# A change to a kernel

A Trainium2 kernel in raw Bass. Each change is traced through the code before it is run; then its result is given, and at the end why.

## The inputs

The reference program's inputs, by name, type and shape:

~~~text
x: float32 [3125, 256]
src: int32 [103125]
dst: int32 [103125]
edge_attr_8: float32 [103125, 8]
edge_weight: float32 [103125]
L0_gnn_Wq: float32 [256, 256]
L0_gnn_Wk: float32 [256, 256]
L0_gnn_Wv: float32 [256, 256]
L0_gnn_Wo: float32 [256, 256]
L0_ffn_router_w1: float32 [256, 128]
L0_ffn_router_b1: float32 [128]
L0_ffn_router_w2: float32 [128, 6]
L0_ffn_router_b2: float32 [6]
L0_ffn_expert_w1: float32 [6, 256, 256]
L0_ffn_expert_b1: float32 [6, 256]
L0_ffn_expert_w2: float32 [6, 256, 256]
L0_ffn_expert_b2: float32 [6, 256]
L0_ffn_expert_w3: float32 [6, 256, 256]
L0_ffn_expert_b3: float32 [6, 256]
L1_gnn_weight: float32 [256, 256]
L1_gnn_attn_l: float32 [4, 64]
L1_gnn_attn_r: float32 [4, 64]
L1_ffn_Wr: float32 [256, 8]
L1_ffn_br: float32 [8]
L1_ffn_W1: float32 [8, 256, 256]
L1_ffn_b1: float32 [8, 256]
L1_ffn_g1: float32 [8, 256]
L1_ffn_be1: float32 [8, 256]
L1_ffn_m1: float32 [8, 256]
L1_ffn_v1: float32 [8, 256]
L1_ffn_W2: float32 [8, 256, 256]
L1_ffn_b2: float32 [8, 256]
L1_ffn_g2: float32 [8, 256]
L1_ffn_be2: float32 [8, 256]
L1_ffn_m2: float32 [8, 256]
L1_ffn_v2: float32 [8, 256]
L1_ffn_Wo: float32 [8, 256, 256]
L1_ffn_bo: float32 [8, 256]
L2_gnn_W: float32 [2, 128, 256]
L2_gnn_b: float32 [2, 128]
L2_gnn_a: float32 [2, 256]
L2_ffn_weight: float32 [256, 256]
L2_ffn_bias: float32 [256]
L3_gnn_W: float32 [256, 256]
L3_gnn_b: float32 [256]
L3_ffn_gamma: float32 [256]
L3_ffn_beta: float32 [256]
L3_ffn_Wr: float32 [256, 8]
L3_ffn_br: float32 [8]
L3_ffn_W1: float32 [8, 256, 512]
L3_ffn_b1: float32 [8, 512]
L3_ffn_W2: float32 [8, 512, 256]
L3_ffn_b2: float32 [8, 256]
~~~

## The kernel

This version passes the check below. Parts that the changes do not touch are left out, as marked.

~~~python
import concourse.bass as bass
from concourse import mybir
from contextlib import ExitStack
fp32 = mybir.dt.float32
i32 = mybir.dt.int32
bf16 = mybir.dt.bfloat16
ALU = mybir.AluOpType
ACT = mybir.ActivationFunctionType
AX = mybir.AxisListType
P = 128
N = 3125
F = 256
E = 103125
TILES = -(-N // P)
NP = TILES * P
GROUP = 5
GROUPS = TILES // GROUP
# ... lines 18 to 22 left out
    def sb(self, name, shape, dt=fp32):
        return self.ctx.enter_context(self.nc.sbuf_tensor(f"{self.name}_{name}", shape, dt))
# ... lines 25 to 31 left out
        self.nc.all_engine_barrier()
def rows(dram, g, n):
    return dram[bass.ds(g * n, n), :].rearrange("(t p) d -> p t d", p=P)
def across(vector, n):
    return vector.rearrange("(a n) -> a n", a=1).to_broadcast([P, n])
# ... lines 37 to 43 stand in the diff
    own_res = res_dram is not None and res_dram is not a_dram
    with ExitStack() as ctx:
        s = Scope(nc, ctx, name)
        ident = s.sb("ident", [P, P])
        w = s.sb("w", [P, 2, row])
        bias = s.sb("bias", [P, row]) if bias_dram is not None else None
        dotv = [s.sb(f"dotv{i}", [P, F]) for i in range(len(dots))]
# ... lines 51 to 56 stand in the diff
        epsb = s.sb("epsb", [P, 1])
        xn = [s.sb(f"xn{v}", [P, GROUP, F]) for v in range(2)]
        xT = [s.sb(f"xT{v}", [P, GROUP, 2, P]) for v in range(2)]
        prod = s.sb("prod", [P, F]) if dots else None
        og = [s.sb(f"og{v}", [P, GROUP, row]) for v in range(2)] if rows_to is None else None
        tp = s.ps("tp", [P, 3 * 512])
        po = [s.ps(f"po{i}", [P, 1024]) for i in range(2)]
        if numbers is not None:
# ... lines 65 to 68 left out
        parts = [(v, n0, n1) for v in range(2) for n0, n1 in ((0, 3 * P), (3 * P, GROUP * P))] if numbers is not None else []
# ... lines 70 to 76 left out
        std_ready = s.sem("std_ready")
        xn_ready = s.sem("xn_ready")
# ... lines 79 to 83 left out
        n_const = 1 + len(w_drams) + (bias is not None) + len(dots)
        add_more, vector_group = beside(s) if beside else (None, None)
        gather_rows, normalize_group = normalize(s, a_loaded) if normalize else (None, None)
        def tiles_of(g):
            return slice(g * GROUP, (g + 1) * GROUP)
        with nc.Block() as block:
            @block.sync
            def _(sp):
# ... lines 92 to 103 left out
                if bias is not None:
                    sp.dma_start(bias[:, 0:nout], across(bias_dram, nout)).then_inc(const_loaded, 16)
# ... lines 106 to 122 left out
                if ahead:
                    sp.wait_ge(ahead_loaded, 16 * len(ahead))
            @block.gpsimd
            def _(pool):
                pool.memset(epsb[:], EPS).then_inc(eps_set, 1)
# ... lines 128 to 132 left out
            def _(act):
                def read_numbers(g, i0, i1):
                    for i, (v, n0, n1) in list(enumerate(parts))[i0:i1]:
                        act.wait_ge(number_made, g * len(parts) + i + 1)
                        act.activation(numbers[:, v, g * GROUP * P + n0:g * GROUP * P + n1], p_number[:, 0:n1 - n0],
                                       ACT.Identity, bias=bias[:, nout + v:nout + v + 1]).then_inc(number_read, 1)
                def deviation(g):
                    if g < GROUPS and not normalize:
                        act.wait_ge(var_ready, g + 1)
                        act.activation(std[:], mv[:, :, 1], ACT.Sqrt, bias=epsb[:, 0:1]).then_inc(std_ready, 1)
# ... lines 143 to 158 left out
            def _(pe):
                def turn(g):
                    pe.wait_ge(xn_ready, g + 1)
# ... lines 162 to 177 left out
                def spread_number(g, i):
# ... lines 179 to 181 left out
                    if g * len(parts) + i:
                        pe.wait_ge(number_read, g * len(parts) + i)
# ... lines 184 to 204 left out
            def _(dve):
# ... lines 206 to 229 left out
                def scale(g):
                    if g >= 2:
                        dve.wait_ge(turned, g - 1)
                    if normalize:
                        normalize_group(dve, g, xn[g % 2], xn_ready)
                        return
                    dve.wait_ge(std_ready, g + 1)
                    dve.reciprocal(rstd[:], std[:])
                    dve.drain()
                    for t in range(GROUP):
                        last = dve.tensor_scalar(xn[g % 2][:, t, :], a[:, g * GROUP + t, :], mv[:, t, 0:1], rstd[:, t:t + 1],
                                                 ALU.subtract, ALU.mult)
                    last.then_inc(xn_ready, 1)
                def take(g, t):
                    at = g * GROUP + t
                    dve.wait_ge(product_ready, at + 1)
                    if t == 0 and g >= 2 and rows_to is None:
                        dve.wait_ge(stored[g % 2], 16 * len(out_drams) * (g // 2))
                    src, to = po[at % 2][:, 0:row], og[g % 2][:, t, :] if rows_to is None else rows_to[:, at, :]
                    if bias is None and res is not None and res_dram is not None:
                        dve.tensor_tensor(to, src, res[:, at, :], ALU.add).then_inc(tile_out, 1)
                    elif bias is None:
                        dve.tensor_copy(to, src).then_inc(tile_out, 1)
                    elif res_dram is not None:
                        dve.tensor_tensor(to, src, bias[:], ALU.add)
                        dve.drain()
                        dve.tensor_tensor(to, to, res[:, at, :], ALU.add).then_inc(tile_out, 1)
                    else:
                        dve.tensor_tensor(to, src, bias[:], ALU.add).then_inc(tile_out, 1)
                def prepare(g):
# ... lines 260 to 284 stand in the diff
    MB = H // P
    halves = [(0, 3), (3, GROUP)]
    banks = [(0, 2), (2, 4), (4, 5)]
    BANKS = len(banks)
    OUT = Ex * BANKS
    HID = Ex * 2 * 2 * MB
    TURN = 256
    MIXED_AT, SCALED_AT, ROUTED_FROM, CHOSEN_AT = 0, 1, 3, 6
    with ExitStack() as ctx:
        s = Scope(nc, ctx, name)
        ident = s.sb("ident", [P, P])
        wa = s.sb("wa", [P, Ex, 2, H])
        wb = s.sb("wb", [P, Ex, 2, F])
        wc = s.sb("wc", [P, Ex, 2, F])
        bc = s.sb("bc", [Ex, F])
        rw = s.sb("rw", [P, 2, Ex])
        rb = s.sb("rb", [P, Ex])
        hb = [s.sb(f"hb{i}", [P, Ex, MB]) for i in range(2)]
        hs = [s.sb(f"hs{i}", [P, Ex, MB]) for i in range(2)]
        bn = [[s.sb(f"bn{i}{j}", [P, Ex, MB]) for j in range(4)] for i in range(2)]
        epsb = s.sb("epsb", [P, 2])
# ... lines 306 to 315 left out
        xn = s.sb("xn", [P, GROUP, F])
# ... lines 317 to 341 left out
        std_ready = s.sem("std_ready")
        xn_ready = s.sem("xn_ready")
# ... lines 344 to 360 left out
        loads = [(ident[:], ident_dram), (rw[:], router[0].rearrange("(k p) n -> p k n", p=P)), (rb[:], across(router[1], Ex))]
# ... lines 362 to 370 left out
        with nc.Block() as block:
            @block.sync
            def _(sp):
# ... lines 374 to 378 left out
                for e in range(Ex):
                    for to, of in ((wa, w1), (wb, w2), (wc, w3)):
                        sp.dma_start(to[:, e], of[e].rearrange("(k p) n -> p k n", p=P)).then_inc(weights_loaded[e], 16)
                    if e == 0:
                        sp.dma_start(bc[:], b3).then_inc(bias_loaded, 16)
# ... lines 384 to 398 left out
            def _(act):
                def deviation(g):
                    act.wait_ge(var_ready, g + 1)
                    act.activation(std[:], mv[:, :, 1], ACT.Sqrt, bias=epsb[:, 0:1]).then_inc(std_ready, 1)
# ... lines 403 to 409 left out
                def hidden(g, e, layer):
                    j = HID * g + made(e, layer, 0) - MB
                    for t0, t1 in halves:
                        for m in range(MB):
                            act.wait_ge(hidden_product, j + 1)
                            act.activation((h1, h2)[layer][:, m, t0 * P:t1 * P], pA[:, j % 4, 0:(t1 - t0) * P],
                                           hidden_act[layer][0], bias=hb[layer][:, e, m:m + 1],
                                           scale=hs[layer][:, e, m:m + 1]).then_inc(hidden_ready, 1)
# ... lines 418 to 425 left out
                for b in bn:
                    act.activation(b[3][:], b[3][:], ACT.Sqrt, bias=epsb[:, 1:2]).then_inc(bn_std, 1)
                exponentials(0)
                act.wait_ge(bn_ready, 1)
                for g in range(GROUPS):
                    for e in range(Ex):
                        for layer in range(2):
                            hidden(g, e, layer)
                            step = (e - ROUTED_FROM) * 2 + layer
# ... lines 435 to 442 left out
            def _(pe):
                def turn(i):
                    if i % GROUP == 0:
                        pe.wait_ge(xn_ready, i // GROUP + 1)
# ... lines 447 to 501 left out
                pe.wait_ge(const_loaded, 16 * len(loads))
# ... lines 503 to 507 left out
                for g in range(GROUPS):
                    for e in range(Ex):
                        if g == 0:
                            pe.wait_ge(weights_loaded[e], 48)
                        for layer in range(2):
                            products(g, e, layer)
                            step = (e - ROUTED_FROM) * 2 + layer
# ... lines 515 to 523 left out
            def _(dve):
# ... lines 525 to 557 left out
                def norm(g):
                    for t in range(GROUP):
                        dve.bn_stats(stats[:, t, :], x[g % 2][:, t, :])
                    dve.drain()
                    for t in range(GROUP):
                        last = dve.bn_aggr(mv[:, t, :], stats[:, t, :])
                    last.then_inc(var_ready, 1)
                    dve.wait_ge(std_ready, g + 1)
                    dve.reciprocal(rstd[:], std[:])
                    dve.drain()
                    if g:
                        dve.wait_ge(turned, GROUP * g)
                    for t in range(GROUP):
                        last = dve.tensor_scalar(xn[:, t, :], x[g % 2][:, t, :], mv[:, t, 0:1], rstd[:, t:t + 1],
                                                 ALU.subtract, ALU.mult)
                    last.then_inc(xn_ready, 1)
                    dve.drain()
                def choose(g):
# ... lines 576 to 582 left out
                    dve.tensor_tensor(z2[:], z[:], wide(top), ALU.subtract).then_inc(shifted, 1)
# ... lines 584 to 616 left out
                dve.tensor_tensor(score[:], score[:], by_tile(mix_top[:]), ALU.subtract).then_inc(mix_shifted, 1)
# ... lines 618 to 626 left out
                dve.wait_ge(const_loaded, 16 * len(loads))
                fold_features()
                choose(0)
                for g in range(GROUPS):
                    add_base(g)
                    for e in range(Ex):
                        combine(g, e)
                        if g + 1 < GROUPS:
                            if e == MIXED_AT:
                                mix(g + 1)
                            if e == SCALED_AT:
                                norm(g + 1)
# ... lines 639 to 642 left out
SLABS = 3
ROW = F + 4
TARGET_ROW, CHOICE, AHEAD, SHARE = F, F + 1, F + 2, F + 3
def sparse_moe_phase(nc, name, ident_dram, before_dram, x_dram, out_dram, sorted_dram, router, gate, w1, act_1, b1,
                     w2, b2, w3, b3, inner_norm=None, slab=None, clear=None, kept=None, beside=None):
    Ex, _, H = w1.shape
    MB = H // P
    deep = w2 is not None
    KC = 2 if deep else MB
# ... lines 652 to 654 left out
    cuts = [0, 5, 10, 15, 20, 23, 25] if slab else [0, 5, 10, 15, 20, 25]
    parts = list(zip(cuts, cuts[1:]))
    PARTS = len(parts)
    norms = 2 if inner_norm else 1
    exps = 2 if gate == "softmax_top2_softmax" else 1
# ... lines 660 to 666 stand in the diff
            wa = s.sb("wa", [P, Ex, 2, H])
            wb = s.sb("wb", [P, Ex, 2, F]) if deep else None
            bc = s.sb("bc", [P, Ex, F])
            ha = s.sb("ha", [P, Ex, MB])
            hb = s.sb("hb", [P, Ex, 2]) if deep else None
            rb = s.sb("rb", [P, Ex])
        ones = s.sb("ones", [P, P])
        if slab:
# ... lines 675 to 677 left out
            wc = slabs[:].rearrange("p s n -> p (s n)")[:, 0:Ex * KC * F].rearrange("p (e k f) -> p e k f", e=Ex, k=KC)
        elif not kept:
            wc = s.sb("wc", [P, Ex, KC, F])[:]
        if routed:
            if not kept:
                rw1 = s.sb("rw1", [P, 2, P])
                rb1 = s.sb("rb1", [P, 1])
                rw2 = s.sb("rw2", [P, Ex])
# ... lines 686 to 691 left out
        epsb = s.sb("epsb", [P, 1])
        zero = s.sb("zero", [P, ROW])
        if not slab and not kept:
            x = s.sb("x", [P, TILES, F])
        xn = s.sb("xn", [P, TILES, ROW])
# ... lines 697 to 772 left out
        std_ready = s.sem("std_ready")
        xn_ready = s.sem("xn_ready")
# ... lines 775 to 842 left out
        with nc.Block() as block:
            @block.sync
            def _(sp):
# ... lines 846 to 872 left out
                if not kept:
                    for e in range(Ex):
                        sp.dma_start(wc[:, e], w3[e].rearrange("(k p) n -> p k n", p=P)).then_inc(late_loaded[e], 16)
# ... lines 876 to 909 left out
            def _(pool):
# ... lines 911 to 929 left out
                for g in range(PARTS):
                    wait_apart(place_ready, g + 1)
                    for t in range(*parts[g]):
                        for c in range(2):
                            pool.indirect_dma_start(out=sorted_dram, in_=xn[:, t, :], in_offset=None,
# ... lines 935 to 950 left out
            def _(act):
                act.wait_ge(pool_set, 1)
                if consts:
                    act.wait_ge(const_loaded, 16 * len(consts))
                def exponentials(g):
# ... lines 956 to 965 stand in the diff
                        exponentials(step - 1)
                    if step < PARTS:
                        act.wait_ge(turned, step + 1)
                        if step > 0:
                            act.wait_ge(logits_ready, step)
# ... lines 971 to 973 left out
                        if routed:
                            for i, (t0, t1) in enumerate(halves(step)):
                                act.wait_ge(router_hidden, HALVES[step] + i + 1)
                                act.activation(rh[:, t0 * P:t1 * P], pA[i][:, 0:(t1 - t0) * P], ACT.Relu,
                                               bias=rb1[:, 0:1]).then_inc(router_act, 1)
                        if slab and step != PARTS - 3:
                            exponentials(step)
# ... lines 981 to 984 left out
                def run(e, b):
                    for j in range(HID):
                        act.wait_ge(hidden_product, b * HID + (j + 1))
                        if j < MB:
                            to, bias = h1[:, j, :], ha[:, e, j:j + 1]
                        else:
                            to, bias = h2[:, j - MB, :], hb[:, e, j - MB:j - MB + 1]
                        act.activation(to, pA[j][:, 0:PAIR], act_1, bias=bias).then_inc(hidden_ready, 1)
                blocks_of(act, run)
            @block.tensor
            def _(pe):
# ... lines 996 to 998 left out
                def turn_group(g):
                    pe.wait_ge(xn_ready, norms * g + norms)
# ... lines 1001 to 1007 left out
                def route_group(g):
                    pe.wait_ge(xT_ready, g + 1)
                    if routed:
                        for i, (t0, t1) in enumerate(halves(g)):
                            for k in range(2):
                                last = nc.tensor.matmul(pA[i][:, 0:(t1 - t0) * P], rw1[:, k, :],
                                                        all_xT[:, k, t0 * P:t1 * P], start=(k == 0), stop=(k == 1))
                            last.then_inc(router_hidden, 1)
                        pe.wait_ge(router_act, HALVES[g + 1])
                    if g > 1:
                        pe.wait_ge(logits_read, g - 1)
                    for t in range(size(g)):
                        logits = pA[2 + g % 2][:, t * Ex:(t + 1) * Ex]
                        if routed:
                            last = nc.tensor.matmul(logits, rh[:, t * P:(t + 1) * P], rw2[:], start=True, stop=True)
                        else:
                            for k in range(2):
                                last = nc.tensor.matmul(logits, all_xT[:, k, t * P:(t + 1) * P], rw[:, k, :],
                                                        start=(k == 0), stop=(k == 1))
                    last.then_inc(logits_ready, 1)
# ... lines 1028 to 1046 left out
                if slab:
                    for j in range(TILES):
                        sum_slab(j, (lambda: route_group(PARTS - 2)) if j == TILES - 1 else None)
                        if j == 2:
                            pe.wait_ge(const_loaded, 16 * len(consts))
                        for g, (_, t1) in enumerate(parts[:-2]):
                            if j == t1 + 1:
                                turn_group(g)
                            elif j == t1 + 2:
                                route_group(g)
                            elif j == t1 + 3:
                                count_group(g)
                        if j == TILES - 2:
                            turn_group(PARTS - 2)
                    count_group(PARTS - 2)
                    turn_group(PARTS - 1)
                    route_group(PARTS - 1)
                    count_group(PARTS - 1)
                    pe.wait_ge(value_ready, TILES)
                else:
# ... lines 1067 to 1075 stand in the diff
                            c = k * PAIR + a * P
                            last = nc.tensor.transpose(pX[:, c:c + P], xs[:, a, k * P:(k + 1) * P], ident[:])
                    last.then_inc(xs_turned, 1)
                def run(e, b):
                    pe.wait_ge(xs_ready, b + 1)
                    for m in range(MB):
                        for k in range(2):
                            last = nc.tensor.matmul(pA[m][:, 0:PAIR], wa[:, e, k, m * P:(m + 1) * P], xT[:, k, :],
# ... lines 1084 to 1087 left out
                    if deep:
                        pe.wait_ge(hidden_ready, b * HID + MB)
                        for m in range(2):
                            for k in range(2):
                                last = nc.tensor.matmul(pA[MB + m][:, 0:PAIR], wb[:, e, k, m * P:(m + 1) * P], h1[:, k, :],
# ... lines 1093 to 1096 left out
                    for a in range(2):
                        for k in range(KC):
                            last = nc.tensor.matmul(pX[:, (a + 1) * 512:(a + 1) * 512 + F], last_h[:, k, a * P:(a + 1) * P],
                                                    wc[:, e, k, :], start=(k == 0), stop=(k == KC - 1))
                        last.then_inc(out_product, 1)
                if weights:
                    pe.wait_ge(weights_loaded, 16 * len(weights))
                pe.wait_ge(plan_ready, 1)
                pe.wait_ge(xs_loaded, 16)
                turn()
# ... lines 1107 to 1112 stand in the diff
                        dve.wait_ge(x_loaded[at // GROUP], 16)
                    for i in range(norms):
                        of = x if i == 0 else xn
                        for t in range(n):
                            dve.bn_stats(stats[:, t, :], of[:, at + t, 0:F])
                        dve.drain()
                        for t in range(n):
                            last = dve.bn_aggr(mv[:, t, :], stats[:, t, :])
                        last.then_inc(var_ready, 1)
                        dve.wait_ge(std_ready, norms * g + i + 1)
                        dve.reciprocal(rstd[:, 0:n], std[:, 0:n])
                        dve.drain()
                        for t in range(n):
                            last = dve.tensor_scalar(xn[:, at + t, 0:F], of[:, at + t, 0:F], mv[:, t, 0:1],
                                                     rstd[:, t:t + 1], ALU.subtract, ALU.mult)
                        if i == 1:
                            dve.drain()
                            every = [P, n, F]
                            mine = xn[:, of_part(g), 0:F]
                            dve.tensor_tensor(mine, mine, gamma[:].rearrange("p (a n) -> p a n", a=1).to_broadcast(every), ALU.mult)
                            dve.drain()
                            last = dve.tensor_tensor(mine, mine, beta[:].rearrange("p (a n) -> p a n", a=1).to_broadcast(every),
                                                     ALU.add)
                        last.then_inc(xn_ready, 1)
                        dve.drain()
                def choose(g):
# ... lines 1139 to 1145 left out
                    dve.tensor_tensor(z, pA[2 + g % 2][:, 0:n * Ex].rearrange("p (t e) -> p t e", e=Ex),
                                      rb[:].rearrange("p (a e) -> p a e", a=1).to_broadcast(wide), ALU.add).then_inc(logits_read, 1)
                    dve.drain()
                    for i in range(exps):
                        dve.tensor_reduce(top, z, AX.X, ALU.max)
                        dve.drain()
                        dve.tensor_tensor(z2, z, over_experts(top), ALU.subtract).then_inc(shifted, 1)
# ... lines 1153 to 1194 left out
                def put(g):
                    mine, n = of_part(g), size(g)
                    spot = spot_all[:, 0:n]
                    dve.wait_ge(prefix_ready, g + 1)
                    for t in range(n):
                        dve.tensor_tensor(offset[:, t + 1, :], offset[:, t, :], pS[:, 256 + t * Ex:256 + (t + 1) * Ex], ALU.add)
                        dve.drain()
                    dve.tensor_tensor(spot, offset[:, 0:n, :], pS[:, 0:n * Ex].rearrange("p (t e) -> p t e", e=Ex),
                                      ALU.add)
                    dve.drain()
                    dve.tensor_copy(offset[:, 0, :], offset[:, n, :])
                    if g == PARTS - 1:
                        dve.drain()
                        dve.tensor_tensor(number[:], offset[:, 0, :], regionf[:], ALU.subtract)
                        dve.drain()
                        dve.tensor_copy(rows_of[:], number[:])
                        dve.drain().then_inc(rows_counted, 1)
                    for c in range(2):
                        dve.tensor_tensor(picked[:, c, mine, :], best[:, c, mine, :], spot, ALU.mult)
                    dve.drain()
                    dve.tensor_reduce(place[:, :, mine], picked[:, :, mine, :], AX.X, ALU.add)
                    dve.drain()
                    dve.tensor_copy(place_i[:, :, mine], place[:, :, mine])
                    dve.drain().then_inc(place_ready, 1)
# ... lines 1219 to 1269 left out
                if slab:
                    dve.wait_ge(slab_bias_loaded, 16)
                    for j in range(TILES):
                        take_slab(j)
                        for g, (_, t1) in enumerate(parts):
                            if j == t1 - 1 and g < PARTS - 1:
                                norm(g)
                            if g < PARTS - 3 and j == t1 + 1:
                                choose(g)
                            if g < PARTS - 3 and j == t1 + 2:
                                put(g)
                        if j == TILES - 3:
                            choose(PARTS - 3)
                            put(PARTS - 3)
                        elif j == TILES - 2:
                            choose(PARTS - 2)
                    norm(PARTS - 1)
                    put(PARTS - 2)
# ... lines 1288 to 1300 stand in the diff
                def copy_turned(b):
                    dve.wait_ge(xs_turned, b + 2)
                    dve.tensor_copy(xT[:].rearrange("p k n -> p (k n)"), pX[:, 0:2 * PAIR]).then_inc(xs_ready, 1)
                    dve.tensor_copy(side[:], xs[:, :, F:ROW]).then_inc(xs_read, 1)
                    dve.drain()
                def share_out(j):
# ... lines 1307 to 1322 left out
                def run(e, b):
# ... lines 1324 to 1326 left out
                    for a in range(2):
                        dve.wait_ge(out_product, b * 2 + (a + 1))
                        dve.tensor_tensor(plain[:, a, :], pX[:, (a + 1) * 512:(a + 1) * 512 + F], bc[:, e, :], ALU.add)\
# ... lines 1330 to 1342 left out
def first_experts(nc, a, ctx):
    def sb(name, shape):
        return ctx.enter_context(nc.sbuf_tensor(f"ffn0_{name}", shape, fp32))
    p = "L0_ffn_"
    Ex, _, H = a[p + "expert_w1"].shape
    x, ident, earlier = sb("x", [P, TILES, F]), sb("ident", [P, P]), sb("earlier", [P, P])
    wa, wb, wc = (sb(n, [P, Ex, 2, F]) for n in ("wa", "wb", "wc"))
    bc, ha, hb = sb("bc", [P, Ex, F]), sb("ha", [P, Ex, H // P]), sb("hb", [P, Ex, 2])
    rw1, rb1, rw2, rb = sb("rw1", [P, 2, P]), sb("rb1", [P, 1]), sb("rw2", [P, Ex]), sb("rb", [P, Ex])
    loads = [(ident[:], a["ident"]), (earlier[:], a["before"]), (rb[:], across(a[p + "router_b2"], Ex)),
             (rw1[:], a[p + "router_w1"].rearrange("(k p) n -> p k n", p=P)),
             (rb1[:], a[p + "router_b1"].rearrange("(p a) -> p a", a=1)), (rw2[:], a[p + "router_w2"])]
    loads += [(to[:, e], a[f"{p}expert_w{i}"][e].rearrange("(k p) n -> p k n", p=P))
# ... lines 1356 to 1362 stand in the diff
                     (a[p + "router_w1"], a[p + "router_b1"], a[p + "router_w2"], a[p + "router_b2"]),
                     "softmax_top2_softmax", a[p + "expert_w1"], ACT.Relu, a[p + "expert_b1"],
                     a[p + "expert_w2"], a[p + "expert_b2"], a[p + "expert_w3"], a[p + "expert_b3"], clear=clear, kept=kept,
                     beside=beside)
def ffn1(nc, a, left, right, x, out, beside):
    p = "L1_ffn_"
    dense_moe_phase(nc, "ffn1", a["ident"], left, right, x, out, (a[p + "Wr"], a[p + "br"]), a[p + "W1"],
                    [(ACT.Relu, *(a[p + n + str(i)] for n in ("b", "g", "be", "m", "v"))) for i in (1, 2)],
                    a[p + "W2"], a[p + "Wo"], a[p + "bo"], beside)
# ... lines 1372 to 1377 left out
SETS = 4
SLOTS = 64
# ... lines 1380 to 1389 left out
EDGE = 1 + HEADS
# ... lines 1391 to 1393 left out
def find_edges(nc, s, perm, edges_dram, edges, pen):
# ... lines 1395 to 1404 left out
    def compute(dve, g):
# ... lines 1406 to 1417 left out
        bias = edges[:].bitcast(fp32)[:, mine, :, 1:EDGE]
# ... lines 1419 to 1425 left out
def front_phase(nc, name, a, ends_dram, keys_dram, order_dram, perm, counts, natural, place, main_bodies, edges, kv_dram,
                q_dram, scratch, plan):
    with ExitStack() as ctx:
        s = Scope(nc, ctx, name)
        before = s.sb("before", [P, P])
# ... lines 1431 to 1475 left out
        ident = s.sb("ident", [P, P])
# ... lines 1477 to 1483 left out
        epsb = s.sb("epsb", [P, 1])
        xn = [s.sb(f"xn{v}", [P, GROUP, F]) for v in range(2)]
# ... lines 1486 to 1512 left out
        std_ready = s.sem("std_ready")
        xn_ready = s.sem("xn_ready")
# ... lines 1515 to 1525 left out
        with nc.Block() as block:
            @block.sync
            def _(sp):
# ... lines 1529 to 1537 left out
                for g in range(2, GROUPS):
                    sp.wait_ge(xn_ready, g - 1)
# ... lines 1540 to 1581 left out
            def _(act):
                def deviate(g):
                    act.wait_ge(var_ready, g + 1)
                    act.activation(std[:], mv[:, :, 1], ACT.Sqrt, bias=epsb[:, 0:1]).then_inc(std_ready, 1)
                def normalize(g):
# ... lines 1587 to 1589 left out
                    for t in range(GROUP):
                        last = act.activation(xn[g % 2][:, t, :], rows_in[g % 2][:, t, :], ACT.Identity,
                                              bias=moved[g % 2][:, t:t + 1], scale=rstd[g % 2][:, t:t + 1])
                    last.then_inc(xn_ready, 1)
# ... lines 1594 to 1632 left out
            def _(pe):
                def turn(g):
                    pe.wait_ge(xn_ready, g + 1)
# ... lines 1636 to 1681 left out
            def _(dve):
# ... lines 1683 to 1690 left out
                def scale(g):
                    if g >= 2:
                        dve.wait_ge(xn_ready, g - 1)
                    dve.wait_ge(std_ready, g + 1)
                    dve.reciprocal(rstd[g % 2][:], std[:])
                    dve.drain()
                    dve.scalar_tensor_tensor(moved[g % 2][:], mv[:, :, 0], -1.0, rstd[g % 2][:], ALU.mult, ALU.mult)
                    dve.drain().then_inc(scale_ready, 1)
# ... lines 1699 to 1848 left out
def attention_phase(nc, name, a, edges, kv_dram, scratch, plan, state_dram):
    with ExitStack() as ctx:
# ... lines 1851 to 1861 left out
        ident = s.sb("ident", [P, P])
# ... lines 1863 to 1874 left out
        index_ready = [s.sem(f"index_ready{k}") for k in range(SETS)]
# ... lines 1876 to 1892 left out
        with nc.Block() as block:
# ... lines 1894 to 1908 left out
            def _(pool):
# ... lines 1910 to 1917 left out
                with rounds(pool) as g:
                    for k in range(SETS):
                        wait_apart(index_ready[k], g)
# ... lines 1921 to 1925 left out
            def _(act):
                def find_index(k):
                    act.activation(index[k][:], p_index[k % 2], ACT.Copy).then_inc(index_ready[k], 1)
# ... lines 1929 to 1933 left out
                for k in range(SETS):
                    act.activation(index[k][:], edge[:, bass.ds(piece(act, k) * R, R), 0], ACT.Copy).then_inc(index_ready[k], 1)
                act.wait_ge(staged[0], 1)
                add_bias(0)
                act.wait_ge(sums_cleared, 1)
                with rounds(act) as g:
                    for k in range(SETS):
                        b, v, after = g * SETS + (k - SETS), k % 2, (k + 1) % SETS
# ... lines 1942 to 1954 stand in the diff
            def _(pe):
                def stage(b, k):
                    at, ahead = piece(pe, b), piece(pe, b + SETS)
                    nc.tensor.matmul(p_q[k % 2], scaled[:], q[:, bass.ds(at // MAIN, 1), :].rearrange("p a d -> p (a d)"),
                                     start=True, stop=True)
                    nc.tensor.matmul(p_bias[k % 2], ident[:], edge[:, bass.ds(at * R, R), 1:EDGE], start=True, stop=True)
                    nc.tensor.matmul(p_index[k % 2], ident[:], edge[:, bass.ds(ahead * R, R), 0], start=True, stop=True)\
                        .then_inc(staged[k], 1)
                pe.wait_ge(const_loaded, 16)
                pe.wait_ge(scaled_ready, 1)
                for k in range(2):
                    stage(k, k)
                with rounds(pe) as g:
# ... lines 1968 to 1980 stand in the diff
                    return ap.rearrange(pattern, **kw).to_broadcast(shape)
                dve.memset(score[0][:, R, :], -BIG)
                dve.memset(p_out[SETS - 1][:], 0.0)
                dve.drain().then_inc(sums_cleared, 1)
                dve.wait_ge(const_loaded, 16)
                dve.tensor_scalar(scaled[:], ident[:], SCALE, None, ALU.mult).then_inc(scaled_ready, 1)
                with rounds(dve) as g:
                    for k in range(SETS):
# ... lines 1989 to 2003 left out
                        dve.tensor_tensor(score[v][:], score[v][:], over(peak[k], [P, R + 1, HEADS], "p (a h) -> p a h", a=1),
                                          ALU.subtract).then_inc(shifted[k], 1)
# ... lines 2006 to 2134 left out
def own_rows(nc, s, loaded, state_dram, place, natural):
# ... lines 2136 to 2142 left out
    def normalize(dve, g, to, ready):
        if g == 0:
            dve.tensor_scalar(degree[:], natural[:, :, 1], 0.0, None, ALU.is_gt)
        dve.wait_ge(loaded[g], 16 * GROUP)
        sums = raw[:, g * GROUP:(g + 1) * GROUP, 0:MSG].rearrange("p t (h d) -> p t h d", h=HEADS)
        dve.reciprocal(inv[:], sums[:, :, :, HD])
# ... lines 2149 to 2155 left out
    return gather, normalize
CAP = 3e38
TABLE_TILES = TILES + 1
DENSE = 22
LATE = TILES - DENSE
BESIDE_TABLES = [(i, j) for i in range(13) for j in range(2)]
BESIDE_DENSE = [(i, j) for i in range(13, SLOTS) for j in range(2)]
# ... lines 2163 to 2169 stand in the diff
        for k in tiles:
            pool.indirect_dma_start(out=link[:, k].rearrange("p s c -> p (s c)"), out_offset=None, in_=links_dram,
                                    in_offset=rows_at(natural[:, k, 0:1])).then_inc(link_loaded, 16)
    def wait(eng):
        eng.wait_ge(link_loaded, 16 * len(tiles))
    return run, wait
def early_links(s, natural, links_dram, link):
    run, wait = gather_links(s, natural, links_dram, link, LINKS[:EARLY], "links_loaded")
    def gather(pool):
        run(pool)
        wait(pool)
    return gather, None
def find_slots(nc, s, natural, links_dram, link, slots, cell_at, cell_of):
    low, high, weight = slots[:, 0], slots[:, 1], slots[:, 2]
    gather_head, wait_head = gather_links(s, natural, links_dram, link, LINKS[EARLY:HEAD], "link_head_loaded")
    gather_rest, wait_rest = gather_links(s, natural, links_dram, link, LINKS[HEAD:], "link_rest_loaded")
# ... lines 2186 to 2301 left out
        ident = s.sb("ident", [P, P])
# ... lines 2303 to 2548 left out
def edge_phase(nc, name, h, number, cells_of, x_dram, out_dram):
# ... lines 2550 to 2557 left out
    with ExitStack() as ctx:
# ... lines 2559 to 2590 left out
        with nc.Block() as block:
# ... lines 2592 to 2612 left out
            def _(act):
                act.activation(fade[:], h[:, :, F + HEADS:F + 2 * HEADS], ACT.Exp, scale=-0.2).then_inc(fade_ready, 1)
                act.wait_ge(rows_ready, 1)
                for n, (b0, b1) in enumerate(passes):
                    w = (b1 - b0) * P
                    with act.Fori(0, GROUPS) as g:
                        for k in range(GROUP):
# ... lines 2620 to 2622 left out
                            for v in range(HEADS):
                                act.wait_ge(exps_used, (g * GROUP + (n * TILES + k)) * HEADS + (v + 1))
                                act.activation(steep[v][:, 0:w], number[:, v, b0 * P:b1 * P], ACT.Exp, scale=-0.8,
                                               bias=minus[:, bass.ds(g * GROUP + k, 1), v]).then_inc(exps_ready, 1)
# ... lines 2627 to 2655 left out
            def _(dve):
# ... lines 2657 to 2679 left out
                for n, (b0, b1) in enumerate(passes):
# ... lines 2681 to 2695 left out
                    def parts(c0, c1):
# ... lines 2697 to 2719 left out
def build_program(nc, a, out):
    def dram(name, shape, dt=fp32):
        return nc.dram_tensor(name, shape, dt, kind="Internal").ap()
    ident = a["ident"]
# ... lines 2724 to 2733 left out
    with nc.sbuf_tensor("perm", [P, ALL_TILES, 4], i32) as perm, \
            nc.sbuf_tensor("counts", [1, ALL_TILES * 2], i32) as counts, \
            nc.sbuf_tensor("main_bodies", [P, TILES], fp32) as main_bodies, \
            nc.sbuf_tensor("place", [P, TILES], i32) as place, \
            nc.sbuf_tensor("natural", [P, TILES, 2], i32) as natural:
        with nc.sbuf_tensor("edges", [P, TILES, SLOTS, EDGE], i32) as edges, \
                nc.sbuf_tensor("scratch", [P, 3, BUCKETS, TILES], fp32) as scratch, \
                nc.sbuf_tensor("first", [P, ALL_BODIES], fp32) as first, \
                nc.sbuf_tensor("piece_of", [P, ALL_BODIES], i32) as piece_of, \
                nc.sbuf_tensor("tile_of", [P, ALL_BODIES], i32) as tile_of, \
                nc.sbuf_tensor("groups", [P, 1], i32) as groups:
            plan = (first, piece_of, tile_of, groups)
            front_phase(nc, "front", a, a["dst_ends"], a["dst_key"], order, perm, counts, natural, place, main_bodies, edges,
# ... lines 2747 to 2751 left out
        with nc.sbuf_tensor("cell_at", [P, 2, LATE, SLOTS], i32) as cell_at, \
                nc.sbuf_tensor("cell_of", [P, 2, LATE, SLOTS], fp32) as cell_of:
            with nc.sbuf_tensor("slots", [P, 3, SLOT_TILES, SLOTS], fp32) as slots:
                with nc.sbuf_tensor("zeros", [P, 640], fp32) as zeros, \
                        nc.sbuf_tensor("link", [P, TILES, SLOTS, 2], i32) as link, ExitStack() as early:
# ... lines 2757 to 2763 stand in the diff
                        nc.sbuf_tensor("right", [P, TILES, F + 8], fp32) as right:
                    projection_phase(nc, "xt", ident, xs[2], [a["L1_gnn_weight"]], [xt],
                                     dots=((a["L1_gnn_attn_l"], 4), (a["L1_gnn_attn_r"], 4)))
                    table_phase(nc, "tables", a, slots, count_rows, weight_slabs, xt, left, right,
                                beside=lambda s: add_cells(s, tables, cell_at, cell_of, BESIDE_TABLES))
                    spill_phase(nc, "spill", perm, counts, a["src"], a["edge_weight"], count_table, weight_table)
                    ffn1(nc, a, left, right, xs[2], xs[4],
                         beside=lambda s: add_cells(s, tables, cell_at, cell_of, BESIDE_DENSE))
        with nc.sbuf_tensor("h", [P, TILES, F + 4], fp32) as h, nc.sbuf_tensor("number", [P, 2, NP], fp32) as number:
            projection_phase(nc, "h", ident, xs[4], [a["L2_gnn_W"]], [], bias_dram=a["L2_gnn_b"],
                             dots=((a["L2_gnn_a_src"], 2), (a["L2_gnn_a_dst"], 2)), rows_to=h, numbers=number)
            edge_phase(nc, "gnn2", h, number, count_rows, xs[4], xs[5])
    with nc.sbuf_tensor("x6", [P, TILES, F], fp32) as x6, nc.sbuf_tensor("hw", [P, TILES, F], fp32) as hw, \
            nc.sbuf_tensor("slabs", [P, SLABS, TILES * P], fp32) as slabs:
        projection_phase(nc, "ffn2", ident, xs[5], [a["L2_ffn_weight"]], [], res_dram=xs[5],
                         bias_dram=a["L2_ffn_bias"], rows_to=x6)
        projection_phase(nc, "hw", ident, None, [a["L3_gnn_W"]], [], kept=x6, rows_to=hw,
                         ahead=[(slabs[:, j, :], weight_slabs[j, :, :]) for j in range(SLABS)])
# ... lines 2782 to 2824 left out
~~~

## The check

Each version is built for the chip and then run in the instruction-level simulator with its race detector on. The run must end, and the outputs must be finite and agree with the reference within bounds. A version can fail by a data race, a semaphore race, a deadlock, NaN or inf, wrong values, a read of memory that it has not written, or a refusal by the build. The simulator fills memory that was never written with NaN and refuses most reads of bytes that still belong to an earlier tile.

## Change 1, to the kernel above

~~~diff
--- before.py
+++ after.py
@@ -37,7 +37,8 @@
 def rows_at(ap):
     return bass.IndirectOffsetOnAxis(ap=ap, axis=0)
 def projection_phase(nc, name, ident_dram, a_dram, w_drams, out_drams, res_dram=None, bias_dram=None,
-                     dots=(), beside=None, normalize=None, kept=None, rows_to=None, numbers=None, ahead=()):
+                     dots=(), beside=None, normalize=None, kept=None, rows_to=None, numbers=None, ahead=(),
+                     measured=None):
     nout = sum(w.shape[1] for w in w_drams)
     row = rows_to.shape[2] if rows_to is not None else sum(o.shape[1] for o in out_drams)
     cuts = [(n, min(n + 512, row)) for n in range(0, row, 512)]
@@ -51,6 +52,7 @@
         a = kept if kept is not None else s.sb("a", [P, TILES, F]) if not normalize else None
         res = s.sb("res", [P, TILES, F]) if own_res else a
         stats = s.sb("stats", [P, GROUP, 6])
+        left_stats = s.sb("left_stats", [P, TILES, 6]) if measured is not None else None
         mv = s.sb("mv", [P, GROUP, 2])
         std = s.sb("std", [P, GROUP])
         rstd = s.sb("rstd", [P, GROUP])
@@ -260,25 +262,40 @@
                     if not normalize:
                         measure(g)
                     scale(g)
+                def weigh_rows(g):
+                    dve.drain()
+                    for t in range(g * GROUP, (g + 1) * GROUP):
+                        dve.bn_stats(left_stats[:, t, :], rows_to[:, t, :])
+                    dve.drain()
+                    for t in range(g * GROUP, (g + 1) * GROUP):
+                        dve.bn_aggr(measured[:, t, :], left_stats[:, t, :])
                 prepare(0)
                 dve.wait_ge(const_loaded, 16 * n_const)
                 if dots:
                     fold()
-                prepare(1)
+                if not normalize:
+                    prepare(1)
                 if own_res:
                     dve.wait_ge(res_loaded, 16)
                 for g in range(GROUPS):
                     take(g, 0)
                     take(g, 1)
-                    if g + 2 < GROUPS and not normalize:
+                    if normalize:
+                        if g > 0:
+                            weigh_rows(g - 1)
+                        if g + 1 < GROUPS:
+                            scale(g + 1)
+                    elif g + 2 < GROUPS:
                         measure(g + 2)
                     take(g, 2)
                     take(g, 3)
-                    if g + 2 < GROUPS:
+                    if g + 2 < GROUPS and not normalize:
                         scale(g + 2)
                     take(g, 4)
                     if vector_group:
                         vector_group(dve, g)
+                if normalize:
+                    weigh_rows(GROUPS - 1)
 MIX = 4
 def dense_moe_phase(nc, name, ident_dram, left, right, x_dram, out_dram, router, w1, hidden_act, w2, w3, b3, beside):
     Ex, _, H = w1.shape
@@ -660,7 +677,9 @@
     with ExitStack() as ctx:
         s = Scope(nc, ctx, name)
         if kept:
-            x, ident, earlier, wa, wb, wc, bc, ha, hb, rw1, rb1, rw2, rb = kept
+            x, ident, earlier, wa, wb, wc, bc, ha, hb, rw1, rb1, rw2, rb, mv_all = kept
+            std_all = s.sb("std_all", [P, TILES])
+            rstd_all = s.sb("rstd_all", [P, TILES])
         else:
             ident = s.sb("ident", [P, P])
             earlier = s.sb("earlier", [P, P])
@@ -956,10 +975,12 @@
                     for i in range(exps):
                         act.wait_ge(shifted, exps * g + i + 1)
                         act.activation(ex_all[:, 0:size(g)], z2_all[:, 0:size(g)], ACT.Exp).then_inc(exp_ready, 1)
+                if kept:
+                    act.activation(std_all[:], mv_all[:, :, 1], ACT.Sqrt, bias=epsb[:, 0:1]).then_inc(std_ready, 1)
                 for step in range(PARTS + 1):
                     if step < PARTS:
                         n = size(step)
-                        for i in range(norms):
+                        for i in range(0 if kept else norms):
                             act.wait_ge(var_ready, norms * step + i + 1)
                             act.activation(std[:, 0:n], mv[:, 0:n, 1], ACT.Sqrt, bias=epsb[:, 0:1]).then_inc(std_ready, 1)
                     if step > 0 and (not slab or step == PARTS - 2):
@@ -1067,9 +1088,10 @@
                     for step in range(PARTS + 1):
                         if step < PARTS:
                             turn_group(step)
-                            route_group(step)
                         if step > 0:
                             count_group(step - 1)
+                        if step < PARTS:
+                            route_group(step)
                 def turn():
                     for a in range(2):
                         for k in range(2):
@@ -1107,6 +1129,16 @@
                 blocks_of(pe, run, None if kept else late_loaded)
             @block.vector
             def _(dve):
+                def scale(g):
+                    if g == 0:
+                        dve.wait_ge(std_ready, 1)
+                        dve.reciprocal(rstd_all[:], std_all[:])
+                        dve.drain()
+                    for t in range(*parts[g]):
+                        last = dve.tensor_scalar(xn[:, t, 0:F], x[:, t, 0:F], mv_all[:, t, 0:1], rstd_all[:, t:t + 1],
+                                                 ALU.subtract, ALU.mult)
+                    last.then_inc(xn_ready, 1)
+                    dve.drain()
                 def norm(g):
                     at, n = parts[g][0], size(g)
                     if not slab and not kept:
@@ -1288,13 +1320,15 @@
                     choose(PARTS - 1)
                     put(PARTS - 1)
                 else:
-                    for step in range(PARTS + 2):
+                    for step in range(PARTS + 1):
                         if step < PARTS:
-                            norm(step)
-                        if step > 1:
-                            put(step - 2)
-                        if 0 < step <= PARTS:
+                            if kept:
+                                scale(step)
+                            else:
+                                norm(step)
+                        if step > 0:
                             choose(step - 1)
+                            put(step - 1)
                 plan()
                 if find_more:
                     find_more(dve)
@@ -1356,7 +1390,7 @@
               for i, to in ((1, wa), (2, wb), (3, wc)) for e in range(Ex)]
     loads += [(bc[:].rearrange("p e f -> p (e f)"), across(a[p + "expert_b3"].rearrange("e f -> (e f)"), Ex * F)),
               (ha[:], a[p + "expert_b1"]), (hb[:], a[p + "expert_b2"])]
-    return (x, ident, earlier, wa, wb, wc[:], bc, ha, hb, rw1, rb1, rw2, rb), loads
+    return (x, ident, earlier, wa, wb, wc[:], bc, ha, hb, rw1, rb1, rw2, rb, sb("mv_all", [P, TILES, 2])), loads
 def ffn0(nc, a, kept, out, by_expert, clear, beside):
     p = "L0_ffn_"
     sparse_moe_phase(nc, "ffn0", a["ident"], a["before"], None, out, by_expert[0:6 * REGION, :],
@@ -1942,13 +1976,13 @@
                         act.wait_ge(shifted[k], g)
                         act.activation(p_weight[v][:, 0:(R + 1) * HEADS], score[v][:].rearrange("p r h -> p (r h)"), ACT.Exp)\
                             .then_inc(weights_ready[k], 1)
+                        find_index(k)
                         act.wait_ge(summed[k - 1], g if k == 0 else g + 1)
                         keep_sums(k - 1)
                         act.wait_ge(stored[after], g * 16 + (16 if k < SETS - 1 else 32))
                         act.activation(score[1 - v][:, R, :], peak[k], ACT.Identity, bias=first[:, bass.ds(b + 1, 1)])
                         act.wait_ge(staged[after], g if k < SETS - 1 else g + 1)
                         add_bias(after)
-                        find_index(k)
                 act.wait_ge(summed[SETS - 1], group_count(act) + 1)
                 keep_sums(SETS - 1)
             @block.tensor
@@ -1968,13 +2002,13 @@
                     for k in range(SETS):
                         b = g * SETS + (k - SETS)
                         pe.wait_ge(msg_ready[k], g)
-                        pe.wait_ge(index_ready[k], g + 1)
-                        stage(b + 2, (k + 2) % SETS)
                         pe.wait_ge(out_ready[k], g)
                         for r in range(R):
                             nc.tensor.matmul(p_out[k][:, 0:MSG], ident[:], got[k][:, r, MSG:2 * MSG], start=(r == 0), stop=False)
                         pe.wait_ge(fade_ready[k], g)
                         nc.tensor.matmul(p_out[k][:, 0:MSG], ident[:], faded[k % 2][:], start=False, stop=True).then_inc(summed[k], 1)
+                        pe.wait_ge(index_ready[k], g + 1)
+                        stage(b + 2, (k + 2) % SETS)
             @block.vector
             def _(dve):
                 def over(ap, shape, pattern, **kw):
@@ -2163,7 +2197,7 @@
 SLOT_TILES = DENSE + 2
 NOWHERE = 999.0
 LINKS = [*range(DENSE, TILES), *range(DENSE)]
-EARLY, HEAD = 5, 16
+EARLY, HEAD = 4, 16
 def gather_links(s, natural, links_dram, link, tiles, name):
     link_loaded = s.sem(name)
     def run(pool):
@@ -2757,7 +2791,7 @@
                     kept, loads = first_experts(nc, a, early)
                     projection_phase(nc, "wo", ident, None, [a["L0_gnn_Wo"]], [], res_dram=xs[0], rows_to=kept[0], ahead=loads,
                                      normalize=lambda s, loaded: own_rows(nc, s, loaded, state, place, natural),
-                                     beside=lambda s: early_links(s, natural, a["links"], link))
+                                     beside=lambda s: early_links(s, natural, a["links"], link), measured=kept[-1])
                     ffn0(nc, a, kept, xs[2], by_expert, (zeros, late_rows),
                          beside=lambda s: find_slots(nc, s, natural, a["links"], link, slots, cell_at, cell_of))
                 with nc.sbuf_tensor("left", [P, TILES, F + 8], fp32) as left, \
~~~

### Trace

1. Hunks in order.
 - `projection_phase` gains `measured`, plus `left_stats` [P, 25, 6].
 - On the vector queue, `weigh_rows` is added. In the `normalize` case `prepare(1)` is dropped, and `scale(g + 1)` moves between `take(g, 1)` and `take(g, 2)`.
 - `sparse_moe_phase` unpacks a 14th item `mv_all` and adds `std_all`, `rstd_all`.
 - ScalarE takes one Sqrt over [P, 25] when `kept`, and the per-step Sqrt loop is skipped.
 - TensorE order becomes turn(step), count(step-1), route(step).
 - VectorE gets a new `scale`. Its loop is PARTS+1 steps, with `choose(step - 1)` then `put(step - 1)`.
 - `first_experts` returns `mv_all`.
 - Attention: `find_index(k)` moves up to just after the exp, and TensorE moves `index_ready` and `stage` after `summed`.
 - `EARLY` goes 5 to 4, and the call passes `measured=kept[-1]`.

2. Names and shapes. The returned tuple holds x, ident, earlier, wa, wb, wc, bc, ha, hb, rw1, rb1, rw2, rb, mv_all: 14, matching the 14 unpacked. `kept[0]` is still x and `kept[-1]` is the [P, 25, 2] tensor. Growth per partition is 200 B for `mv_all`, 600 B for `left_stats` (wo phase only) and 200 B in ffn0. The total cannot be formed, because several buffers are not printed.

3. `weigh_rows(g - 1)` in group g. Are all five tiles written? `take(g-1, 0..4)` precede it on the same queue, and its opening `dve.drain()` separates writes from reads. The second drain separates `bn_stats` from `bn_aggr`. Each tile has its own `left_stats` and `measured` slot, so no slot is reused. For g=1 it covers tiles 0..4; for g=4, tiles 15..19; the tail call covers 20..24. All 25 slots are filled. `take` writes `rows_to` in the `bias is None and res is not None` branch, which is the final value of x, the one `norm` used to measure.

4. Who orders the last `bn_aggr` against ScalarE's read of `mv_all` in ffn0? The tail call carries no increment. The scope ends with `self.nc.all_engine_barrier()`, which lies between the phases. The same barrier stands between the last vector write of `h` and `act.activation(fade[:], h[...])`, and that edge needs completed writes too. The order holds.

5. wo phase, deadlock question. First trip: `prepare(0)` gives xn_ready 1, then take(0,0), take(0,1), then `scale(1)` gives xn_ready 2. Middle trip g=2: `scale(3)` waits `turned` 2, i.e. groups 0 and 1 turned, and group 1's products were already taken. Last: g=3 scales group 4, and g=4 scales nothing. Five increments in all, as before. Could TensorE need xn_ready g+2 before producing tiles 0 and 1 of group g? `turn(g)` waits g+1, but where the loop calls turn(g+1) is in lines left out. If it came before product 5g+1, both queues would stop. No printed line shows it there, so this remains a risk without a finding.

6. `normalize_group` for g+1 follows undrained `bn_aggr`. It touches raw, inv, degree and xn, and none of those is an output of `weigh_rows`.

7. ffn0 deviation. ScalarE has waited `pool_set` 1 before the new Sqrt. The `epsb` fill itself is not printed, though the former Sqrt used it behind the same wait. The Sqrt raises std_ready to 1, and `scale(0)` waits 1, takes the reciprocal and drains. Later parts read `rstd_all` behind that drain. norms is 1 when `inner_norm` is absent, so `turn_group(g)` waits xn_ready g+1 and `scale(g)` increments once per part. Removed waits: `var_ready`, and `std_ready` beyond 1, and nothing in this branch writes mv or reads std any more.

8. ffn0 pipeline with PARTS=5. Step 0: DVE scale(0); PE turn(0), route(0); ACT copies and the router Relu. Step 1: DVE scale(1), then choose(0) needs logits_ready 1, already given by route(0). ACT `exponentials(0)` pairs with choose(0). PE turn(1) has xn_ready 2, then count(0) needs choose(0), and put(0) needs `prefix_ready` 1 from count(0). PE route(1) needs xT_ready 2; ACT reaches it after exponentials(0), `turned` 2 and logits_ready 1. No edge points back. Step 5: choose(4), count(4), put(4), so all five parts are placed.

9. pS reuse. count(g) must not overwrite pS before put(g-1) has read it. count(g) needs choose(g), and on DVE put(g-1) with its drains now precedes choose(g). The buffers read by count(g-1) are rewritten by choose(g), after put(g-1) waited `prefix_ready` g. Logits banks alternate 2 and 3, and `logits_read` is still awaited.

10. Attention, `find_index(k)` early. Is p_index[k % 2] staged? For round 1, k=0, `act.wait_ge(staged[0], 1)` stands before the loop. For k=1, staged[1] >= 1 is awaited in iteration 0. For k=0 in round g+1, iteration 3 awaits g+1. Each read is covered one iteration earlier.

11. Is index[k] still being read by the gather of round g? `act.wait_ge(shifted[k], g)` precedes, and the scores come from that gathered data, although the vector lines between are partly left out. The Pool may start round g+1 sooner, but the old find_index(k) did not await summed[k] either, so got[k] had to be protected by another wait.

12. TensorE stage(b+2) now follows `summed[k]`. It overwrites parity k%2 after index_ready[k] >= g+1. ScalarE is in order, so add_bias(k), from the iteration before, has finished too. msg_ready[k] is still awaited ahead. Bank question: find_index(k) can now overlap stage(b+1) in the other parity. The allocation is not printed; a clash needs p_index of one parity to share a bank with the other parity's tensors.

13. Cycle question. ACT iteration k needs summed[k-1] and then staged[k+1], which is PE iteration k-1's tail; that tail needs index_ready[k-1] g+1, already issued. ACT needed summed[k-1] before staged[k+1] already, so the later stage adds no cycle there. keep_sums(k-1) precedes find_index(k+1), so p_out[k-1] is read three PE iterations before its next overwrite.

14. `EARLY=4`: the slices LINKS[:4] and LINKS[4:16] remain complementary, and `16 * len(tiles)` follows the length.

15. Weighing. No printed line yields a fault. The riskiest new access is ScalarE's read of `mv_all`, closed by the phase barrier. The remaining doubts are the unprinted place of turn(g+1) in the wo phase, the bank of p_index, and space. The forecast is a pass.

Verdict before the run: it passes the check (chance of passing: 79 in 100).

### Result

The version passed the check. It also gave the right result on a Trainium2 chip.

## Why change 1 passed

A near version read memory that it had not written, or went out of bounds:

~~~text
RuntimeError: Attempt to read data for sbuf tensor ffn0_mv_all (id: 125) accessed memory that's potentially conflicting with
  - gnn0_got (line 24, 
~~~

From that version to this one (the hunks that bear on the fault; one other is left out):

~~~diff
--- before.py
+++ after.py
@@ -263,9 +263,17 @@
                         measure(g)
                     scale(g)
+                def weigh_rows(g):
+                    dve.drain()
+                    for t in range(g * GROUP, (g + 1) * GROUP):
+                        dve.bn_stats(left_stats[:, t, :], rows_to[:, t, :])
+                    dve.drain()
+                    for t in range(g * GROUP, (g + 1) * GROUP):
+                        dve.bn_aggr(measured[:, t, :], left_stats[:, t, :])
                 prepare(0)
                 dve.wait_ge(const_loaded, 16 * n_const)
                 if dots:
                     fold()
-                prepare(1)
+                if not normalize:
+                    prepare(1)
                 if own_res:
                     dve.wait_ge(res_loaded, 16)
@@ -273,20 +281,20 @@
                     take(g, 0)
                     take(g, 1)
-                    if g + 2 < GROUPS and not normalize:
+                    if normalize:
+                        if g > 0:
+                            weigh_rows(g - 1)
+                        if g + 1 < GROUPS:
+                            scale(g + 1)
+                    elif g + 2 < GROUPS:
                         measure(g + 2)
                     take(g, 2)
                     take(g, 3)
-                    if g + 2 < GROUPS:
+                    if g + 2 < GROUPS and not normalize:
                         scale(g + 2)
                     take(g, 4)
                     if vector_group:
                         vector_group(dve, g)
-                    if measured is not None:
-                        dve.drain()
-                        for t in range(g * GROUP, (g + 1) * GROUP):
-                            dve.bn_stats(left_stats[:, t, :], rows_to[:, t, :])
-                        dve.drain()
-                        for t in range(g * GROUP, (g + 1) * GROUP):
-                            dve.bn_aggr(measured[:, t, :], left_stats[:, t, :])
+                if normalize:
+                    weigh_rows(GROUPS - 1)
 MIX = 4
 def dense_moe_phase(nc, name, ident_dram, left, right, x_dram, out_dram, router, w1, hidden_act, w2, w3, b3, beside):
@@ -2784,5 +2792,5 @@
                     projection_phase(nc, "wo", ident, None, [a["L0_gnn_Wo"]], [], res_dram=xs[0], rows_to=kept[0], ahead=loads,
                                      normalize=lambda s, loaded: own_rows(nc, s, loaded, state, place, natural),
-                                     beside=lambda s: early_links(s, natural, a["links"], link))
+                                     beside=lambda s: early_links(s, natural, a["links"], link), measured=kept[-1])
                     ffn0(nc, a, kept, xs[2], by_expert, (zeros, late_rows),
                          beside=lambda s: find_slots(nc, s, natural, a["links"], link, slots, cell_at, cell_of))
~~~

The result rests on `mv_all`. `first_experts` allocates it, and nothing fills it unless the "wo" call carries `measured=kept[-1]`. With that argument, `weigh_rows` runs `dve.bn_aggr(measured[:, t, :], left_stats[:, t, :])` on slots 0 to 19 in groups 1 to 4, and the tail `weigh_rows(GROUPS - 1)` fills 20 to 24. All 25 slots are therefore written before ScalarE's `act.activation(std_all[:], mv_all[:, :, 1], ACT.Sqrt` and VectorE's `scale` in "ffn0".

The near version lacks the argument. Its writer stood under `if measured is not None:`, so `measured` stayed None and the block was skipped without an error, while "ffn0" still read the tensor. The message names `ffn0_mv_all` as read over memory of the earlier `gnn0_got`. Most likely the reader is the Sqrt, the first printed use; the message does not name the instruction. The rule comes from the check and the message: most reads of bytes that still belong to an earlier tensor are refused before the new tensor is written.

The new guard is `normalize`, and the only printed call that passes `normalize` also passes `measured`. Moving the statistics and setting `EARLY` to 4 play no part in this message.

The trace in hindsight. The forecast was right. Steps 2 and 3 decided it: `kept[-1]` is the [P, 25, 2] tensor, and all 25 slots are written. Step 15 credits "closed by the phase barrier"; the barrier orders the read, but the passed argument is what supplies the data.

The last sentence of step 13 claims more than the printed waits prove: "three PE iterations before its next overwrite". The cycle argument before it holds. `index_ready[k+1]`, awaited at the tail of PE iteration k+1, is the printed proof that `keep_sums(k-1)` is done. The overwrite comes in iteration k+3, so one whole iteration, k+2, is proved.

Steps 5, 6, 9, 11 and 12 rested partly on left-out lines. The pass settles the open doubts about `turn(g+1)`, the `p_index` banks and space for this version; the chip run also gave the right result.

To carry over. When statistics are moved into an earlier phase through an optional output argument, follow that argument from the call to the writer, and check that every slot which the later phase reads is written. A guard such as `if measured is not None:` hides a missing argument until the read.
